# A change to a kernel

A Trainium2 kernel in raw Bass. Each change is traced through the code before it is run; then its result is given, and at the end why.

## The inputs

From the reference program:

~~~python
kernel_name = 'mk_gnn_preln_d4_gnn_r8_1a58f6'
~~~

The reference program's inputs, by name, type and shape:

~~~text
x: float32 [1250, 512]
src: int32 [40000]
dst: int32 [40000]
edge_attr_20: float32 [40000, 20]
edge_attr_4: float32 [40000, 4]
edge_type_32: int32 [40000]
edge_weight: float32 [40000]
edge_weight1: float32 [40000, 1]
L0_gnn_bases: float32 [8, 512, 512]
L0_gnn_w_comp: float32 [32, 8]
L0_gnn_h_bias: float32 [512]
L1_gnn_W1: float32 [512, 512]
L1_gnn_b1: float32 [512]
L1_gnn_W2: float32 [512, 512]
L1_gnn_b2: float32 [512]
L2_gnn_w_in2f_s: float32 [128, 32]
L2_gnn_w_in2f_v: float32 [128, 32]
L2_gnn_W1: float32 [20, 32]
L2_gnn_b1: float32 [32]
L2_gnn_W2: float32 [32, 192]
L2_gnn_b2: float32 [192]
L2_gnn_w_f2o1_s: float32 [64, 128]
L2_gnn_w_f2o1_v: float32 [64, 128]
L2_gnn_w_f2o2_s: float32 [128, 128]
L2_gnn_w_f2o2_v: float32 [128, 128]
L3_gnn_label: int32 [1]
L3_gnn_W1_l: float32 [512, 512]
L3_gnn_W1_r: float32 [512, 512]
L3_gnn_b1: float32 [512]
L3_gnn_W2_l: float32 [512, 512]
L3_gnn_W2_r: float32 [512, 512]
L3_gnn_b2: float32 [512]
~~~

## The kernel

This version passes the check below. Parts that the changes do not touch are left out, as marked.

~~~python
import concourse.bass as bass
from concourse import mybir
from contextlib import ExitStack
P = 128
NODES, FEAT, EDGES = 1250, 512, 40000
BLOCKS = -(-NODES // P)
LAST = NODES - (BLOCKS - 1) * P
HALF = BLOCKS // 2
KIN = FEAT // P
CHUNKS = 320
REAL_CHUNKS = -(-EDGES // P)
TAIL = EDGES - (REAL_CHUNKS - 1) * P
BASES, RELS = 8, 32
WIN = 16
WINDOWS = -(-NODES // WIN)
DSTP = WINDOWS * WIN
AWIN = WIN * BLOCKS
FULL_QUADS = REAL_CHUNKS // 4
REST = REAL_CHUNKS - 4 * FULL_QUADS
RING = 8
QUAD = 4
LAPS = REAL_CHUNKS // (4 * RING)
STEPS = 81
PLACES = STEPS * QUAD
RADIALS = -(-STEPS // QUAD)
SLOTS = RADIALS * QUAD * QUAD * P
ROW = 32
ZROW = 128
FILLS = 6
YCOL, RCUT, DSTC, SRCC = 20, 24, 25, 26
RAD, HID = 20, 32
MSG = 256
PADDST = 4096
LOG2 = 0.6931471805599453
IS3 = 3.0 ** -0.5
EPS = 1e-5
NEAR = 31
RING_H = 4
UPPER_FIRST = [9, 5, 6, 7, 8, 0, 1, 2, 3, 4]
ADJ_ORDER = [9, 0, 5, 1, 6, 2, 7, 3, 8, 4]
ETS = 8
SLICES = CHUNKS // QUAD // ETS
assert EDGES // P + BLOCKS <= PLACES
def rows(n):
    return P if n < BLOCKS - 1 else LAST
class Count:
    def __init__(self):
        self.n = 0
    def up(self):
        self.n = self.n + 1
        return 1
def graph_layers(nc, src, dst, dst_next, etype, norm, attr, x, bases, w_comp, h_bias, g_w1, g_b1, g_w2, g_b2,
# ... lines 53 to 56 left out
    i32, u16 = mybir.dt.int32, mybir.dt.uint16
    ALU, ACT = mybir.AluOpType, mybir.ActivationFunctionType
    h_rows = nc.dram_tensor("h_rows", (NODES, FEAT), f32).ap()
    x1_rows = nc.dram_tensor("x1_rows", (HALF * P, FEAT), f32).ap()
    slots = nc.dram_tensor("slots", (SLOTS, ROW), f32).ap()
    u_rows = nc.dram_tensor("u_rows", (NODES, P), f32).ap()
    ctx = ExitStack()
    with ctx:
        def sb(scope, name, shape, dt):
            return scope.enter_context(nc.sbuf_tensor(name, shape, dt))
        def sem(name):
            return ctx.enter_context(nc.semaphore(name))
# ... lines 69 to 72 left out
        iota_a = sb(ctx, "iota_a", [P, AWIN], f16)
        src_i = sb(ctx, "src_i", [P, CHUNKS], i32)
        dst_i = sb(ctx, "dst_i", [P, CHUNKS], i32)
        acol = sb(ctx, "acol", [P, CHUNKS], f16)
        srclo = sb(ctx, "srclo", [P, CHUNKS], f16)
        win_i = sb(ctx, "win_i", [1, CHUNKS], i32)
        slot_i = sb(ctx, "slot_i", [P, CHUNKS], i32)
        fits = sb(ctx, "fits", [1, 1], i32)
        start_k = sb(ctx, "start_k", [P, BLOCKS + 1], f32)
        idx_s = sb(ctx, "idx_s", [P, 2, QUAD * QUAD], i32)
        stat6 = sb(ctx, "stat6", [P, BLOCKS, 6], f32)
        mv = sb(ctx, "mv", [P, BLOCKS, 2], f32)
# ... lines 85 to 89 left out
        inv = sb(ctx, "inv", [P, BLOCKS], f32)
        epsb = sb(ctx, "epsb", [P, 1], f32)
        iota_w = sb(ctx, "iota_w", [P, WIN], f32)
        sized_i = sb(ctx, "sized_i", [P, 2], i32)
        one_off = sb(ctx, "one_off", [P, 2], f32)
        turn = sb(ctx, "turn", [P, 2], f32)
        z_scope = ExitStack()
        z = sb(z_scope, "z", [P, KIN, BASES, DSTP], f32)
        zk = [z[:, k, :, :].rearrange("p b d -> p (b d)") for k in range(KIN)]
        x_in = zk[KIN - 1][:, 0:BLOCKS * FEAT].rearrange("p (n f) -> p n f", f=FEAT)
        coef_scope = ExitStack()
        coef = sb(coef_scope, "coef", [P, CHUNKS, BASES], f32)
        offs = sb(coef_scope, "offs", [P, CHUNKS], f16)
        part = ExitStack()
        gath = sb(part, "gath", [P, RING, FEAT], f32)
        et_b = sb(part, "et_b", [QUAD * SLICES, ETS * P], bf16)
        et_sel = sb(part, "et_sel", [QUAD * SLICES, SLICES, QUAD, RELS], bf16)
        norm_f = sb(part, "norm_f", [P, CHUNKS], f32)
        wc_blk = sb(part, "wc_blk", [P, QUAD * BASES], f32)
        wc_part = sb(part, "wc_part", [P, 3, QUAD * BASES], bf16)
        rel_id = sb(part, "rel_id", [P, 1], f32)
        pid = sb(part, "pid", [P, 1], f32)
        pid_i = sb(part, "pid_i", [P, 2], i32)
        inside = sb(part, "inside", [P, 1], f32)
        idx = sb(part, "idx", [P, 2, 2 * RING], i32)
        hit = sb(part, "hit", [P, 2, QUAD, WIN], f32)
        shared = ExitStack()
        et_i = sb(shared, "et_i", [QUAD * SLICES, ETS * P], i32)
        shared.close()
        shared = ExitStack()
        et_1 = sb(shared, "et_1", [P, 2, ETS * P], bf16)
        shared.close()
        spread = sb(part, "spread", [P, 2, QUAD, BASES, WIN], f32)
        part.close()
        tmp_a, tmp_b, tmp_i = gath[:, 7, 0:CHUNKS], gath[:, 6, 0:CHUNKS], gath[:, 5, 0:CHUNKS].bitcast(i32)
        win_f, col_id = gath[0:1, 4, 0:CHUNKS], gath[:, 3, 0:P]
        next_i, rising = gath[:, 2, 0:CHUNKS].bitcast(i32), gath[:, 1, 0:CHUNKS]
        coef_scope.close()
        part = ExitStack()
        cnt = sb(part, "cnt", [P, BLOCKS, DSTP], u16)
        base_t = sb(part, "base_t", [P, KIN, FEAT], f32)
        xt = sb(part, "xt", [P, 2, FEAT], f32)
        hot_s = sb(part, "hot_s", [P, QUAD, P], f16)
        hot_d = sb(part, "hot_d", [P, QUAD, AWIN], f16)
        zero_t = sb(part, "zero_t", [P, ZROW], f32)
        att = sb(part, "att", [P, 2, QUAD, ROW], f32)
        part.close()
        z_scope.close()
        sort_t = cnt[:, :, :].rearrange("p s d -> p (s d)").bitcast(f32)
        run_sum, place, blk_f, slot_f, blk_i, in_blk = (sort_t[:, CHUNKS * i:CHUNKS * (i + 1)] for i in range(6))
        blk_i, in_blk = blk_i.bitcast(i32), in_blk[:, 0:CHUNKS // 2].bitcast(bf16)
        x_low = [z[:, 2, m, 0:FEAT] for m in range(HALF)]
        x_add = [z[:, 1, m, 0:FEAT] for m in range(HALF)]
        bias0 = z[:, 2, 5, 0:FEAT]
        deg_part = [z[:, 3, 0, 0:HALF * P], z[:, 3, 1, 0:NODES - HALF * P]]
        x_high = [z[:, 0, j, 0:FEAT] for j in range(5)]
        late = ExitStack()
        shared = ExitStack()
        adj_any = sb(shared, "adj_any", [P, BLOCKS, NODES], f32)
        shared.close()
        adj = sb(late, "adj", [P, BLOCKS, NODES], f32r)
        xs = sb(late, "xs", [P, BLOCKS, FEAT], f32)
        hs = sb(late, "hs", [P, BLOCKS, FEAT], f32r)
        ht = sb(late, "ht", [P, KIN, NODES], f32)
        shared = ExitStack()
        hl = sb(shared, "hl", [P, BLOCKS, FEAT], f32r)
        hr = sb(shared, "hr", [P, RING_H, FEAT], f32)
        shared.close()
        u = sb(late, "u", [P, QUAD, QUAD, P], f32)
        msg = sb(late, "msg", [P, 2, QUAD, MSG], f32)
        hot = sb(late, "hot", [P, 2, QUAD, P], f32)
        soft = sb(late, "soft", [P, 2, QUAD * P], f32)
        hid = sb(late, "hid", [P, 2, QUAD * P], f32)
        wa = sb(late, "wa", [P, KIN, FEAT], f32)
        seg_i = sb(late, "seg_i", [1, PLACES], i32)
        wb = sb(late, "wb", [P, KIN, FEAT], f32)
        b_a = sb(late, "b_a", [P, FEAT], f32)
# ... lines 167 to 174 left out
        py = sb(late, "py", [P, 2, QUAD, 2 * HID], f32)
        vy = sb(late, "vy", [P, QUAD, 3, HID], f32)
        v_sum = sb(late, "v_sum", [P, QUAD, HID], f32)
        sw = sb(late, "sw", [P, QUAD, HID], f32)
        src_of = sb(late, "src_of", [P, 2, QUAD * QUAD, 1], i32)
        at_t = sb(late, "at_t", [P, QUAD * P], f32)
        iota_h = sb(late, "iota_h", [P, P], f32)
# ... lines 182 to 195 left out
        ps_all = ctx.enter_context(nc.psum_tensor("ps", [P, 8, 512], f32))
        ps = [ps_all[:, i, :] for i in range(8)]
        acc = ps_all[:, 3:8, :].rearrange("p i n -> p (i n)")
        def semaphores(names):
            return [sem(n) for n in names.split()]
# ... lines 201 to 216 left out
        g_idx, g_gath, g_spread, g_pe, g_add, edges_done = semaphores(
            "g_idx g_gath g_spread g_pe g_add edges_done")
        in_ok, rank_pe, rank_ok, cnt_zero = semaphores("in_ok rank_pe rank_ok cnt_zero")
        hot_ok, a_pe, a_add, ga_hot, ga_pe, ga_add, cnt_done = semaphores(
            "hot_ok a_pe a_add ga_hot ga_pe ga_add cnt_done")
        tile_pe, half_pe, o_free, o_done, att_ok = semaphores(
            "tile_pe half_pe o_free o_done att_ok")
# ... lines 224 to 230 left out
        dve_o, act_o = semaphores("dve_o act_o")
        ld_w1, ld_mu, ld_w3, ld_w4, ld_w5, ld_next, split_ok = semaphores("ld_w1 ld_mu ld_w3 ld_w4 ld_w5 ld_next split_ok")
        RANK_PACE = HALF - 1
        COUNTS, FIRST_COUNT = HALF + 2, BLOCKS
        TURN = (5, 4)
        OCT = 2 * QUAD
        OCTS = REAL_CHUNKS // OCT
        LOW_OCT, LOW_STEP = ((BASES + 2) * KIN + 3 - FIRST_COUNT) * COUNTS // OCT, 2
        LAST_ORDER = [HALF - 1, 0, 1, 2, 3]
        assert REAL_CHUNKS == OCTS * OCT + 1 and LOW_OCT + HALF * LOW_STEP < OCTS
        assert FIRST_COUNT + -(-REAL_CHUNKS // COUNTS) <= (2 * BASES - 1) * KIN
        REAL_QUADS = -(-REAL_CHUNKS // QUAD)
        ATT_DONE = [16 * len([t for t in range(REAL_CHUNKS) if t // QUAD % 2 == par]) for par in range(2)]
        def steps(eng, n, first, last, body, skip=0):
            for i in range(skip, first):
                body(i)
            with eng.Fori(first, n - last) as i:
                body(i)
            for i in range(n - last, n):
                body(i)
        def valid(st):
            return not isinstance(st, int) or 0 <= st < STEPS
        def message_steps(eng, body):
            for st in range(-QUAD, 8):
                body(st, st // QUAD, st % 2, st % 8)
            with eng.Fori(1, STEPS // 8) as i:
                for s8 in range(8):
                    body(i * 8 + s8, i * 2 + s8 // QUAD, s8 % 2, s8)
            for st in range(STEPS // 8 * 8, STEPS):
                body(st, st // QUAD, st % 2, st % 8)
        def more(r):
            return not isinstance(r, int) or r < RADIALS
        def loaded(r, rpar):
            return (r - rpar) * 8 + 16
        def lap16(st, s):
            return 2 * (st - s) + 16 * (s // 8) + 16
        def in_reg(eng, value):
            return value if isinstance(value, int) else eng.to_reg(value)
        def after(eng, s, value):
            if not isinstance(value, int) or value > 0:
                eng.wait_ge(s, value)
        block = ctx.enter_context(nc.Block())
        @block.sync
        def _(sp):
# ... lines 275 to 297 left out
            def attributes(g, par, lap):
                after(sp, st_att[par], 16 * QUAD * lap)
                sp.dma_start(att[:, par, :, :], attr[:, bass.ds(g * QUAD, QUAD), :]).then_inc(ld_att[par], 16)
            def attribute_pair(i):
                for par in range(2):
                    attributes(2 * i + par, par, i)
# ... lines 304 to 306 left out
            for par in range(2):
                sp.wait_ge(st_att[par], ATT_DONE[par])
            sp.wait_ge(cnt_zero, 2)
            for c in range(QUAD):
                h = slice(HID * c, HID * (c + 1))
                sp.dma_start(w1_blk[HID * c:HID * c + RAD, h], m_w1).then_inc(ld_mp, 16)
                sp.dma_start(w2_blk[h, P * c:P * (c + 1)], m_w2).then_inc(ld_mp, 16)
                sp.dma_start(b1_c[h, :], m_b1).then_inc(ld_mp, 16)
            sp.dma_start(b2_f[:, 0, :], m_b2.to_broadcast([3, P])).then_inc(ld_mp, 16)
            def sorted_quad(qn, par):
                if not isinstance(qn, int) or qn >= 2:
                    sp.wait_ge(u_in[QUAD - 1], 64 * (qn - 1))
                    sp.wait_ge(t_pe, qn - 1)
                    sp.wait_ge(y_ok, qn - 1)
                sp.dma_start(at[:, par, :, :, :].rearrange("p s c w -> p (s c w)"),
                             slots[bass.ds(qn * QUAD * QUAD * P, QUAD * QUAD * P), :].rearrange(
                                 "(p t) w -> p (t w)", p=P)).then_inc(ld_at[par], 16)
# ... lines 324 to 334 left out
            for t, w in ((b_a, s_b1), (b_b, s_b2)):
                sp.dma_start(t[:, :], w.to_broadcast([P, FEAT])).then_inc(ld_w3, 16)
            def sorted_pair(i):
                for par in range(2):
                    sorted_quad(2 * i + par, par)
# ... lines 340 to 351 left out
        def _(act):
            def normed_rows(k, i, n, src_t, to):
                r = rows(n)
                act.wait_ge(ln_rs, BLOCKS * k + i + 1)
                return nc.scalar.activation(to, src_t[0:r, n, :], ACT.Relu, bias=nmr[0:r, n:n + 1], scale=rstd[0:r, n:n + 1])
            def std_of(k, i, n):
                r = rows(n)
                act.wait_ge(ln_stat, BLOCKS * k + i + 1)
                nc.scalar.activation(std[0:r, n:n + 1], mv[0:r, n, 1:2], ACT.Sqrt, bias=epsb[0:r, :]).then_inc(ln_std, 1)
            def row_slot(q, n):
                after(act, tr_pe, q - RING_H + 1)
                return hr[0:rows(n), q % RING_H, :]
            def evacuate_transposed(q, n):
                r = rows(n)
                act.wait_ge(tr_pe, q + 1)
                nc.scalar.activation(ht[:, :, n * P:n * P + r],
                                     ps[TURN[q % 2]][:, :].rearrange("p (k c) -> p k c", k=KIN)[:, :, 0:r], ACT.Copy)\
                    .then_inc(ht_ok, 1)
            def upper_part(p, n, scale=1.0):
                r = rows(n)
                act.wait_ge(lin_pe, p + 1)
                nc.scalar.activation(hs[0:r, n, :], ps[6 + p % 2][0:r, :], ACT.Copy, scale=scale).then_inc(hi_ok, 1)
            act.wait_ge(const, 1)
            def clear(to, n):
                nc.scalar.activation(to, epsb[:, :].to_broadcast([P, n]), ACT.Copy, scale=0.0).then_inc(z_zero_a, 1)
            clear(zk[3][:, BLOCKS * FEAT:BASES * DSTP], BASES * DSTP - BLOCKS * FEAT)
            clear(zk[2][:, 0:BASES * DSTP // 2], BASES * DSTP // 2)
            for n in range(BLOCKS + 1):
                if n < BLOCKS:
                    std_of(0, n, n)
                if n == 1:
                    act.wait_ge(ld_wc, 16 * QUAD)
                    nc.scalar.activation(wc_part[:, 0, :], wc_blk[:, :], ACT.Copy).then_inc(wc_up, 1)
                if n:
                    normed_rows(0, n - 1, n - 1, x_in, x_in[0:rows(n - 1), n - 1, :]).then_inc(ln_h, 1)
                if n == 1:
                    act.wait_ge(wc_low, 1)
                    nc.scalar.activation(wc_part[:, 1, :], wc_blk[:, :], ACT.Copy).then_inc(wc_up, 1)
            clear(zk[2][:, BASES * DSTP // 2:], BASES * DSTP // 2)
            act.wait_ge(st_h, 16 * BLOCKS)
            clear(x_in.rearrange("p n f -> p (n f)"), BLOCKS * FEAT)
            act.wait_ge(edges_done, 1)
            def base_tile(use, k):
                if use:
                    act.wait_ge(tile_pe, (use - 1) * KIN + k + 1)
                act.dma_start(base_t[:, k, :], bases[use % BASES, k * P:(k + 1) * P, :]).then_inc(ld_base[k], 16)
            for use in range(BASES + 1):
                for k in range(KIN):
                    base_tile(use, k)
                if use == 1:
                    for k in range(2):
                        act.dma_start(w1_t[k], g_w1[k * P:(k + 1) * P, :]).then_inc(ld_w1, 16)
            for m in range(HALF):
                if m < HALF - 1:
                    act.wait_ge(half_pe, m + 1)
                else:
                    act.wait_ge(tile_pe, BASES * KIN)
                nc.scalar.activation(x_low[m], ps[m], ACT.Copy).then_inc(o_free, 1)
            act.dma_start(bias0, h_bias.to_broadcast([P, FEAT])).then_inc(ld_bias, 16)
            for k in range(KIN):
                base_tile(BASES + 1, k)
                act.dma_start(x_add[k], x[k * P:(k + 1) * P, :]).then_inc(ld_xl, 16)
            act.dma_start(x_add[HALF - 1], x[(HALF - 1) * P:HALF * P, :]).then_inc(ld_xl, 16)
            for k in range(KIN):
                base_tile(BASES + 2, k)
                m = HALF + k
                act.dma_start(x_high[m - HALF], x[m * P:m * P + P, :]).then_inc(ld_xh, 16)
            m = BLOCKS - 1
            act.dma_start(x_high[m - HALF][0:LAST, :], x[m * P:m * P + LAST, :]).then_inc(ld_xh, 16)
            for k in range(KIN):
                base_tile(BASES + 3, k)
            for k in range(2, KIN):
                act.dma_start(w1_t[k], g_w1[k * P:(k + 1) * P, :]).then_inc(ld_w1, 16)
            for use in range(BASES + 4, 2 * BASES):
                for k in range(KIN):
                    base_tile(use, k)
            for m in range(HALF):
                act.wait_ge(o_done, m + 1)
# ... lines 430 to 433 left out
            for i in range(BLOCKS + 4):
# ... lines 435 to 441 left out
                if 5 <= i < BLOCKS:
                    act.wait_ge(o_done, BLOCKS)
                    s = UPPER_FIRST[i - HALF]
                    nc.scalar.activation(adj[:, s, :], cnt[:, s, 0:NODES], ACT.Copy).then_inc(adj_act, 1)
                if i >= 4:
                    n = UPPER_FIRST[i - 4]
# ... lines 448 to 452 left out
                    if i == 4:
                        act.dma_start(wb[:, :, :], g_w2.rearrange("(k p) f -> p k f", p=P)).then_inc(ld_w12, 16)
                        for t, w in ((b_a, g_b1), (b_b, g_b2)):
                            act.dma_start(t[:, :], w.to_broadcast([P, FEAT])).then_inc(ld_w12, 16)
            act.wait_ge(adj_ok, BLOCKS)
            act.dma_start(ws_t[:, :], m_ws).then_inc(ld_mu, 16)
# ... lines 459 to 468 left out
            for n in range(BLOCKS + 2):
# ... lines 470 to 474 left out
                if n >= 2:
                    m = n - 2
                    r = rows(m)
                    act.wait_ge(u_pe, m + 1)
                    nc.scalar.activation(u_out[0:r, m, :], ps[6 + m % 2][0:r, 0:P], ACT.Copy, scale=scale_b)\
                        .then_inc(u_ev, 1)
                    act.wait_ge(u_ev, m + 1)
                    act.dma_start(u_rows[m * P:m * P + r, :], u_out[0:r, m, :]).then_inc(st_u, 16)
            def radial(st, r, par, s8):
# ... lines 484 to 493 left out
                if more(r + 1) and s8 % QUAD == 0:
                    act.wait_ge(t_pe, r + 2)
                    after(act, h_pe, r + 1)
                    nc.scalar.activation(at_t[:, :], ps[2][:, :], ACT.Copy).then_inc(t_act, 1)
                if more(r + 1) and s8 % QUAD == 1:
                    act.wait_ge(h_pe, r + 2)
# ... lines 500 to 502 left out
                    act.wait_ge(act_o, 2 * (r + 1) + 1)
                    nc.scalar.activation(soft[:, 0, :], soft[:, 0, :], ACT.Exp, scale=-1.0).then_inc(act_o, 1)
                if more(r + 1) and s8 % QUAD == 2:
                    act.wait_ge(act_o, 2 * (r + 1) + 2)
# ... lines 507 to 512 left out
            for i in range(0, HALF, 2):
                nc.scalar.activation(agg[:, i * 512:(i + 1) * 512], ps[3 + i], ACT.Copy).then_inc(agg_ok, 1)
            act.wait_ge(ld_mq, 16 * 5)
            scale_f = (2 * HID) ** -0.5
            n_o = Count()
            n_o.n = 2 * RADIALS
            for n in range(-2, BLOCKS + 4):
# ... lines 520 to 527 left out
                if 0 <= n - 1 < BLOCKS:
# ... lines 529 to 533 left out
                    act.wait_ge(act_o, n_o.n)
                    nc.scalar.activation(rstd[0:r, m:m + 1], std[0:r, m:m + 1], ACT.Exp, scale=-0.5).then_inc(ln_std, 1)
                if 0 <= n + 1 < BLOCKS:
                    m = n + 1
# ... lines 538 to 565 left out
            for n in range(BLOCKS):
                upper_part(3 * BLOCKS + n, n)
        @block.gpsimd
        def _(pool):
            nc.gpsimd.iota(pid_i[:, 0:1], pattern=[[0, 1]], base=0, channel_multiplier=1)
            nc.gpsimd.iota(pid[:, :], pattern=[[0, 1]], base=0, channel_multiplier=1,
                           allow_small_or_imprecise_dtypes=True)
            nc.gpsimd.iota(col_id, pattern=[[1, P]], base=0, channel_multiplier=0,
                           allow_small_or_imprecise_dtypes=True)
            nc.gpsimd.iota(iota_a[:, :], pattern=[[1, AWIN]], base=0, channel_multiplier=0,
                           allow_small_or_imprecise_dtypes=True)
            nc.gpsimd.iota(iota_w[:, :], pattern=[[1, WIN]], base=0, channel_multiplier=0,
                           allow_small_or_imprecise_dtypes=True)
            nc.gpsimd.memset(ones[:, :], 1.0)
            nc.gpsimd.memset(ones_b[:, :], 1.0)
            nc.gpsimd.memset(epsb[:, :], EPS)
            nc.gpsimd.memset(slot_i[:, :], 0)
            nc.gpsimd.memset(wc_blk[:, :], 0.0).then_inc(const, 1)
            nc.gpsimd.iota(et_sel[:, :, :, :], pattern=[[QUAD, SLICES], [1, QUAD], [0, RELS]], base=0,
                           channel_multiplier=-1, allow_small_or_imprecise_dtypes=True).then_inc(row_ok, 1)
            pool.wait_ge(fit_ok, 1)
            nc.gpsimd.memset(zk[0], 0.0).then_inc(z_zero, 1)
            nc.gpsimd.memset(zk[1], 0.0).then_inc(z_zero, 1)
            pool.wait_ge(st_h, 16 * BLOCKS)
            def gather_lap(i, par, first, chunks=2 * RING):
                at_chunk = i * 4 * RING + par * 2 * RING
                nc.gpsimd.tensor_copy(idx[:, par, :], src_i[:, bass.ds(at_chunk, 2 * RING)]).then_inc(idx_ok, 1)
                indexed = in_reg(pool, i * 2 + par + 1)
                for c in range(chunks):
# ... lines 595 to 598 left out
                    if c == 0:
                        pool.wait_ge(idx_ok, indexed)
                    nc.gpsimd.indirect_dma_start(
                        out=gath[:, c % RING, :], out_offset=None, in_=h_rows,
                        in_offset=bass.IndirectOffsetOnAxis(ap=idx[:, par, c:c + 1], axis=0))\
                        .then_inc(gathered[c % RING], 16)
            with pool.If(pool.value_load(fits[0:1, 0:1], min_val=0, max_val=1) == 1):
                for par in range(2):
                    gather_lap(0, par, par == 0)
                with pool.Fori(1, LAPS) as i:
                    for par in range(2):
                        gather_lap(i, par, False)
                gather_lap(LAPS, 0, False)
                gather_lap(LAPS, 1, False, REAL_CHUNKS - LAPS * 4 * RING - 2 * RING)
            with pool.Else():
                with pool.Fori(0, REAL_CHUNKS) as c:
                    used = in_reg(pool, c * WINDOWS + 1)
                    pool.wait_ge(fit_ok, 1)
                    pool.wait_ge(g_add, used)
                    nc.gpsimd.tensor_copy(idx[:, 0, 0:1], src_i[:, bass.ds(c, 1)]).then_inc(g_idx, 1)
                    indexed = in_reg(pool, c + 1)
                    pool.wait_ge(fit_ok, 1)
                    pool.wait_ge(g_idx, indexed)
                    nc.gpsimd.indirect_dma_start(
                        out=gath[:, 0, :], out_offset=None, in_=h_rows,
                        in_offset=bass.IndirectOffsetOnAxis(ap=idx[:, 0, 0:1], axis=0)).then_inc(g_gath, 16)
            pool.wait_ge(edges_done, 1)
            nc.gpsimd.memset(zero_t[:, :], 0.0).then_inc(zero_ok, 1)
            pool.wait_ge(rank_ok, 1)
            nc.gpsimd.memset(cnt[:, :, :].rearrange("p s d -> p (s d)").bitcast(i32), 0).then_inc(cnt_zero, 1)
            pool.wait_ge(st_zero, 16 * FILLS)
            def scatter_quad(g, g8, lap, rows_of=(P,) * QUAD):
                par, turn_of, at_quad = g8 % 2, g8 // QUAD, g8 % QUAD
                if at_quad == 0:
                    nc.gpsimd.tensor_copy(idx_s[:, turn_of, :], slot_i[:, bass.ds(g * QUAD, QUAD * QUAD)]).then_inc(att_ok, 1)
                    copied = in_reg(pool, lap * 2 + turn_of + 1)
                    pool.wait_ge(st_zero, 16 * FILLS)
                    pool.wait_ge(att_ok, copied)
                loaded = in_reg(pool, lap * 64 + g8 // 2 * 16 + 16)
                pool.wait_ge(rank_ok, 1)
                pool.wait_ge(ld_att[par], loaded)
                for c, r in enumerate(rows_of):
                    nc.gpsimd.indirect_dma_start(
                        out=slots, out_offset=bass.IndirectOffsetOnAxis(
                            ap=idx_s[0:r, turn_of, at_quad * QUAD + c:at_quad * QUAD + c + 1], axis=0),
                        in_=att[0:r, par, c, :], in_offset=None).then_inc(st_att[par], 16)
            with pool.Fori(0, REAL_QUADS // 8) as i:
                for g8 in range(8):
                    scatter_quad(i * 8 + g8, g8, i)
            for g in range(REAL_QUADS // 8 * 8, REAL_QUADS):
                scatter_quad(g, g % 8, g // 8, (P,) * QUAD if g < FULL_QUADS else (TAIL,))
            pool.wait_ge(adj_ok, BLOCKS)
            for par in range(2):
                pool.wait_ge(st_att[par], ATT_DONE[par])
            nc.gpsimd.iota(iota_h[:, :], pattern=[[1, P]], base=0, channel_multiplier=0,
                           allow_small_or_imprecise_dtypes=True)
            nc.gpsimd.memset(w1_blk[:, :], 0.0)
            nc.gpsimd.memset(w2_blk[:, :], 0.0).then_inc(cnt_zero, 1)
            pool.wait_ge(st_u, 16 * BLOCKS)
            def gather_dst(st, par, s8):
# ... lines 659 to 663 left out
                after(pool, m_ok, used)
                at_i = at[:, s8 // QUAD, s8 % QUAD, :, :].bitcast(i32)
                for c in range(QUAD):
                    nc.gpsimd.indirect_dma_start(
                        out=u[:, s8 % QUAD, c, :], out_offset=None, in_=u_rows,
                        in_offset=bass.IndirectOffsetOnAxis(ap=at_i[:, c, DSTC:DSTC + 1], axis=0))\
# ... lines 670 to 678 left out
        def _(pe):
            mm = nc.tensor.matmul
            pe.wait_ge(const, 2)
            pe.wait_ge(win_out, 1)
            mm(ps[5][:, 0:CHUNKS], ones[0:1, :], win_f, start=True, stop=True).then_inc(win_pe, 1)
            pe.wait_ge(cnt_in, 1)
            mm(ps[6][0:1, 0:1], inside[:, 0:1], ones[:, 0:1], start=True, stop=True).then_inc(cnt_pe, 1)
            def spread_types(i):
                j, half = i // 2, i % 2
                mm(ps[3 + half][:, :], et_sel[:, j, :, :].rearrange("p q r -> p (q r)"), et_b[:, half * 4 * P:(half + 1) * 4 * P],
                   start=True, stop=True).then_inc(et_pe, 1)
# ... lines 690 to 709 left out
            def add_edges(bank, h_slot, s_of):
                for k in range(KIN):
                    last = mm(bank[:, k * P:(k + 1) * P], gath[:, h_slot, k * P:(k + 1) * P],
                              s_of.rearrange("p b d -> p (b d)"), start=True, stop=True)
                return last
            def edge_ring(i, first, chunks=RING):
                for slot in range(chunks):
                    if slot % QUAD == 0:
                        pe.wait_ge(spread_ok, i * 2 + slot // QUAD + 1)
                    pe.wait_ge(gathered[slot], i * 16 + 16)
                    if not first:
                        pe.wait_ge(z_add, i * RING + slot - RING + 2)
                    add_edges(ps[slot], slot, spread[:, slot // QUAD, slot % QUAD, :, :]).then_inc(z_pe, 1)
# ... lines 723 to 734 left out
                def transpose_rows(q, n, vectors=False):
                    r = rows(n)
                    pe.wait_ge(h_row, q + 1)
                    after(pe, ht_ok, q - 1)
                    bank, h = ps[TURN[q % 2]], hr[0:r, q % RING_H, :]
                    for k in range(KIN):
                        part = h[:, k - 1 + P:FEAT:3] if vectors and k else h[:, k * P:(k + 1) * P]
                        last = nc.tensor.transpose(bank[:, k * P:k * P + r], part, ident[0:r, 0:r])
                    last.then_inc(tr_pe, 1)
                def product(p, q, n, w):
                    r = rows(n)
                    pe.wait_ge(ht_ok, q + 1)
                    after(pe, split_ok, p - 1)
                    for k in range(KIN):
                        last = mm(ps[6 + p % 2][0:r, :], ht[:, k, n * P:n * P + r], w[k], start=(k == 0), stop=(k == KIN - 1))
                    last.then_inc(lin_pe, 1)
                def aggregate(lap, n, bank, order=range(BLOCKS)):
                    r = rows(n)
                    for i, s in enumerate(order):
                        if n == 0:
                            if lap == 0:
                                pe.wait_ge(adj_ok, i + 1)
                            pe.wait_ge(split_ok, lap * BLOCKS + (UPPER_FIRST.index(s) if lap == 0 else i) + 1)
                        for part in (upper, lower):
                            last = mm(bank[0:r, :], graph[0:rows(s), s, n * P:n * P + r], part[0:rows(s), s, :],
                                      start=(i == 0 and part is upper), stop=(i == BLOCKS - 1 and part is lower))
                    last.then_inc(agg_pe, 1)
                def weight(t):
                    return [t[:, k, :] for k in range(KIN)]
# ... lines 764 to 785 left out
                def u_product(n):
                    r = rows(n)
                    pe.wait_ge(ht_ok, 2 * BLOCKS + n + 1)
                    if n == 0:
                        pe.wait_ge(split_ok, 2 * BLOCKS)
                    after(pe, u_ev, n - 1)
                    for j in range(4):
                        last = mm(ps[6 + n % 2][0:r, j * HID:(j + 1) * HID], ht[:, j, n * P:n * P + r],
                                  (ws_t if j == 0 else wv_t)[:, :], start=True, stop=True)
                    last.then_inc(u_pe, 1)
# ... lines 796 to 811 left out
                def load_places(ap):
                    return nc.values_load_multi_w_load_instructions(
                        ap, engines=[mybir.EngineType.PE], min_val=0, max_val=MSG * (BLOCKS - 1),
                        skip_runtime_bounds_check_because="counted on the chip")[1]
# ... lines 816 to 909 left out
            def rank(k):
                pe.wait_ge(in_ok, k + 1)
                mm(ps[5][:, 0:CHUNKS], below[:, :], in_blk, start=True, stop=True)
                mm(ps[6][:, 0:CHUNKS], ones_b[:, :], in_blk, start=True, stop=True).then_inc(rank_pe, 1)
            def count(t):
                pe.wait_ge(hot_ok, t + 1)
                if t >= 2:
                    pe.wait_ge(a_add, t)
                mm(ps[5 + t % 2][:, 0:AWIN], hot_s[:, t % QUAD, :], hot_d[:, t % QUAD, :], start=True, stop=True)\
                    .then_inc(a_pe, 1)
            def degrees():
                pe.wait_ge(cnt_done, 1)
                for n in range(BLOCKS):
                    r = rows(n)
                    part_of, a = deg_part[n // HALF], n % HALF * P
                    last = mm(ps[7][0:r, n:n + 1], part_of[:, a:a + r], ones[:, 0:1], start=True, stop=True)
                last.then_inc(deg_pe, 1)
            def base_products(between):
                pe.wait_ge(edges_done, 1)
                between(-1)
                def product_of(half, b, k, j):
                    n = half * HALF + j
                    return mm(ps[j][0:rows(n), :], z[:, k, b, n * P:n * P + rows(n)], base_t[:, k, :],
                              start=(b == 0 and k == 0), stop=(b == BASES - 1 and k == KIN - 1))
                for use in range(2 * BASES - 1):
                    half, b = use // BASES, use % BASES
                    for k in range(KIN):
                        pe.wait_ge(ld_base[k], 16 * (use + 1))
                        for j in range(HALF):
                            if half and b == 0 and k == 0:
# ... lines 940 to 954 left out
            def rank_and_count(i):
                if (i + 1) % RANK_PACE == 0 and (i + 1) // RANK_PACE < BLOCKS:
                    rank((i + 1) // RANK_PACE)
                tile, j = i // HALF, i % HALF
                t = (tile - FIRST_COUNT) * COUNTS
                if tile >= FIRST_COUNT:
                    for c in range(t + j * COUNTS // HALF, t + (j + 1) * COUNTS // HALF):
                        if c < REAL_CHUNKS:
                            count(c)
# ... lines 964 to 976 left out
        def _(dve):
# ... lines 978 to 981 left out
                def stats(i):
                    if i < BLOCKS:
                        n = order[i]
                        ready(n)
                        v.bn_stats(stat6[0:rows(n), n, :], src_t[0:rows(n), n, :]).then_inc(dve_o, n_v.up())
                        at_stat[i] = n_v.n
                    if 1 <= i < BLOCKS + 1:
                        n, r = order[i - 1], rows(order[i - 1])
                        dve.wait_ge(dve_o, at_stat[i - 1])
                        v.bn_aggr(mv[0:r, n, :], stat6[0:r, n, :]).then_inc(ln_stat, 1)
# ... lines 992 to 1014 left out
            dve.wait_ge(ld_tab, 32)
            v.tensor_scalar(win_f, dst_i[0:1, :], 0.0, float(DSTP - WIN), ALU.max, ALU.min).then_inc(win_out, 1)
            v.tensor_scalar(win_i[0:1, :], dst_i[0:1, :], 0.0, float(DSTP - WIN), ALU.max, ALU.min)
            v.tensor_scalar(tmp_i, src_i[:, :], P - 1, None, ALU.bitwise_and).then_inc(dve_o, n_v.up())
# ... lines 1019 to 1022 left out
            dve.wait_ge(win_pe, 1)
            v.tensor_tensor(tmp_a, dst_i[:, :], ps[5][:, 0:CHUNKS], ALU.subtract).then_inc(dve_o, n_v.up())
            dve.wait_ge(dve_o, n_v.n)
            v.tensor_scalar(offs[:, :], tmp_a, -1.0, float(WIN), ALU.max, ALU.min)
# ... lines 1027 to 1051 left out
            def split_weights():
                dve.wait_ge(wc_up, 1)
                v.tensor_tensor(wc_blk[:, :], wc_blk[:, :], wc_part[:, 0, :], ALU.subtract).then_inc(wc_low, 1)
            def split_rest():
                dve.wait_ge(wc_low, 1)
                dve.wait_ge(wc_up, 2)
                v.tensor_tensor(wc_part[:, 2, :], wc_blk[:, :], wc_part[:, 1, :], ALU.subtract).then_inc(wc_ok, 1)
                dve.wait_ge(ld_norm, 16)
# ... lines 1060 to 1074 left out
            def beside(i):
                if i == 2:
                    split_weights()
                if i >= 3:
                    coefficients(i - 3)
                if i == 4:
                    split_rest()
# ... lines 1082 to 1084 left out
            def load4(ap, most):
                return nc.values_load_multi_w_load_instructions(
                    ap, engines=[mybir.EngineType.DVE], min_val=0, max_val=most,
                    skip_runtime_bounds_check_because="clamped or counted on the chip")[1]
            def make_hit(g, par):
                v.tensor_tensor(hit[:, par, :, :], iota_w[:, :].unsqueeze(1).broadcast_to([P, QUAD, WIN]),
                                offs[:, bass.ds(g * QUAD, QUAD)].unsqueeze(2).broadcast_to([P, QUAD, WIN]),
                                ALU.is_equal).then_inc(hit_ok, 1)
            def make_spread(g, par):
                dve.wait_ge(hit_ok, g + 1)
                v.tensor_tensor(spread[:, par, :, :, :],
                                hit[:, par, :, :].unsqueeze(2).broadcast_to([P, QUAD, BASES, WIN]),
                                coef[:, bass.ds(g * QUAD, QUAD), :].unsqueeze(3).broadcast_to([P, QUAD, BASES, WIN]),
                                ALU.mult).then_inc(spread_ok, 1)
            def add_chunk(t, bank, w):
                dve.wait_ge(z_pe, t + 1)
                dve.wait_ge(z_add, t + 1)
                zw = z[:, :, :, bass.ds(w, WIN)]
                v.tensor_tensor(zw, zw, bank[:, :].rearrange("p (k b d) -> p k b d", k=KIN, b=BASES), ALU.add)\
                    .then_inc(z_add, 1)
            def add_quad(g, par, further, chunks=QUAD):
                w = load4(win_i[0:1, bass.ds(g * QUAD, QUAD)], DSTP - WIN)
                for q in range(chunks):
                    if q == 3 and further:
                        dve.wait_ge(z_pe, g * QUAD + QUAD)
                        make_spread(g + 2, par)
                    add_chunk(g * QUAD + q, ps[par * QUAD + q], w[q])
                    if q == 0 and further:
                        make_hit(g + 2, par)
# ... lines 1114 to 1154 left out
            dve.wait_ge(dve_o, n_v.n)
            v.memset(blk_f[:, REAL_CHUNKS:CHUNKS], -1.0)
            v.memset(blk_f[TAIL:P, REAL_CHUNKS - 1:REAL_CHUNKS], -1.0)
            v.memset(slot_f, 0.0).then_inc(dve_o, n_v.up())
            for k in range(BLOCKS):
                dve.wait_ge(dve_o, n_v.n)
                v.tensor_scalar(in_blk, blk_f, float(k), None, ALU.is_equal).then_inc(in_ok, 1)
                dve.wait_ge(rank_pe, k + 1)
                v.tensor_tensor_scan(run_sum, ones[:, 0:1].to_broadcast([P, CHUNKS]), ps[6][:, 0:CHUNKS],
                                     start_k[:, k:k + 1], ALU.mult, ALU.add).then_inc(dve_o, n_v.up())
                dve.wait_ge(dve_o, n_v.n)
                v.tensor_scalar(sized_i[:, 0:1], run_sum[:, CHUNKS - 1:CHUNKS], P - 1.0, None, ALU.add)\
                    .then_inc(dve_o, n_v.up())
                v.tensor_tensor(place, run_sum, ps[5][:, 0:CHUNKS], ALU.add).then_inc(dve_o, n_v.up())
                dve.wait_ge(dve_o, n_v.n - 1)
                v.tensor_scalar(sized_i[:, 1:2], sized_i[:, 0:1], 7, 7, ALU.logical_shift_right, ALU.logical_shift_left)\
                    .then_inc(dve_o, n_v.up())
                dve.wait_ge(dve_o, n_v.n - 1)
                v.tensor_tensor(place, place, in_blk, ALU.mult).then_inc(dve_o, n_v.up())
                dve.wait_ge(dve_o, n_v.n - 1)
                v.tensor_copy(start_k[:, k + 1:k + 2], sized_i[:, 1:2]).then_inc(dve_o, n_v.up())
                dve.wait_ge(dve_o, n_v.n - 1)
                v.tensor_tensor(slot_f, slot_f, place, ALU.add).then_inc(dve_o, n_v.up())
            dve.wait_ge(dve_o, n_v.n)
            low_bits, high_bits = place.bitcast(i32), run_sum.bitcast(i32)
            v.tensor_copy(blk_i, slot_f).then_inc(dve_o, n_v.up())
            dve.wait_ge(dve_o, n_v.n)
            v.tensor_scalar(low_bits, blk_i, P - 1, 4, ALU.bitwise_and, ALU.logical_shift_left)
            v.tensor_scalar(high_bits, blk_i, 11, 11, ALU.logical_shift_right, ALU.logical_shift_left)
            v.tensor_scalar(blk_i, blk_i, 7, QUAD * QUAD - 1, ALU.logical_shift_right, ALU.bitwise_and).then_inc(dve_o, n_v.up())
            dve.wait_ge(dve_o, n_v.n)
            v.tensor_tensor(low_bits, low_bits, high_bits, ALU.bitwise_or).then_inc(dve_o, n_v.up())
            dve.wait_ge(dve_o, n_v.n)
            v.tensor_tensor(slot_i[:, :], low_bits, blk_i, ALU.bitwise_or).then_inc(rank_ok, 1)
            def make_hot(t, slot):
                v.tensor_scalar(hot_s[:, slot, :], iota_a[:, 0:P], srclo[:, bass.ds(t, 1)], None, ALU.is_equal)
                v.tensor_scalar(hot_d[:, slot, :], iota_a[:, :], acol[:, bass.ds(t, 1)], None, ALU.is_equal)\
                    .then_inc(hot_ok, 1)
            def count_oct(g, further=OCT, chunks=OCT):
                w = load4(win_i[0:1, bass.ds(g * OCT, OCT)], DSTP - WIN)
                for q in range(chunks):
                    t = g * OCT + q
                    dve.wait_ge(a_pe, t + 1)
                    dve.wait_ge(a_add, t + 1)
                    cw = cnt[:, :, bass.ds(w[q], WIN)]
                    v.tensor_tensor(cw, cw, ps[5 + q % 2][:, 0:AWIN].rearrange("p (d s) -> p s d", s=BLOCKS), ALU.add)\
                        .then_inc(a_add, 1)
                    if q < further:
                        make_hot(t + QUAD, q % QUAD)
            def take_low(m):
                r = rows(HALF + m)
                dve.wait_ge(o_free, HALF)
                dve.wait_ge(ld_xl, 16 * HALF)
                dve.wait_ge(ld_xh, 16 * HALF)
                dve.wait_ge(ld_bias, 16)
                v.tensor_tensor(x_low[m], x_low[m], x_add[m], ALU.add).then_inc(low_ok, 1)
                v.tensor_tensor(x_high[m][0:r, :], x_high[m][0:r, :], bias0[0:r, :], ALU.add).then_inc(bias_ok, 1)
                dve.wait_ge(low_ok, m + 1)
                v.tensor_tensor(x_low[m], x_low[m], bias0, ALU.add).then_inc(o_done, 1)
            def sum_blocks():
                for i, (a, b) in enumerate(((0, HALF * P), (HALF * P, NODES))):
                    last = v.tensor_reduce(deg_part[i], cnt[:, :, a:b].rearrange("p s d -> p d s"),
                                           mybir.AxisListType.X, ALU.add)
                last.then_inc(cnt_done, 1)
            shared_waits = n_v.n
            def layers(graph, near):
                n_v.n = shared_waits
                def lower_part(p, n, scale=None):
                    r = rows(n)
                    bank, up = ps[6 + p % 2][0:r, :], hs[0:r, n, :].bitcast(f32)
                    dve.wait_ge(hi_ok, p + 1)
                    if scale is None:
                        v.tensor_tensor(hl[0:r, n, :], bank, up, ALU.subtract).then_inc(split_ok, 1)
                    else:
                        v.scalar_tensor_tensor(hl[0:r, n, :], bank, scale, up, ALU.mult, ALU.subtract).then_inc(split_ok, 1)
                def scaled(n):
                    return dis[0:rows(n), n:n + 1]
# ... lines 1232 to 1234 left out
                def degrees():
                    dve.wait_ge(deg_pe, 1)
                    v.tensor_copy(deg[:, 0:BLOCKS - 1], ps[7][:, 0:BLOCKS - 1])
                    v.tensor_copy(deg[0:LAST, BLOCKS - 1:BLOCKS], ps[7][0:LAST, BLOCKS - 1:BLOCKS]).then_inc(deg_ok, 1)
                    dve.wait_ge(deg_ok, 1)
                    v.tensor_scalar(inv[:, :], deg[:, :], 1.0, None, ALU.max).then_inc(dve_o, n_v.up())
                    dve.wait_ge(dve_o, n_v.n)
                    v.reciprocal(inv[:, :], inv[:, :])
                def taken(n):
                    r = rows(n)
                    if n >= HALF:
                        dve.wait_ge(half_pe, HALF + UPPER_FIRST.index(n))
                        v.tensor_tensor(xs[0:r, n, :], ps[n - HALF][0:r, :], x_high[n - HALF][0:r, :], ALU.add)\
                            .then_inc(o_done, 1)
                        dve.wait_ge(o_done, HALF + UPPER_FIRST.index(n) + 1)
                    else:
                        dve.wait_ge(ld_x1, 16)
                def early_lower(i):
                    if i == 3:
                        degrees()
                    if i == 7:
                        dve.wait_ge(deg_sq, 1)
                        v.reciprocal(dis[:, :], dis[:, :]).then_inc(dis_ok, 1)
                        dve.wait_ge(dis_ok, 1)
                    if i >= 8:
                        lower_part(i - 8, UPPER_FIRST[i - 8], scaled(UPPER_FIRST[i - 8]))
                layernorm(1, xs, taken, between=early_lower, order=UPPER_FIRST)
                for s in range(HALF):
# ... lines 1263 to 1265 left out
                    if not near:
                        v.tensor_copy(graph[:, above, :], cnt[:, above, 0:NODES]).then_inc(dve_o, n_v.up())
                        dve.wait_ge(dve_o, n_v.n)
                    diag = graph[0:r, above, above * P:above * P + r]
                    v.tensor_tensor(diag, diag.bitcast(f32), ident[0:r, 0:r], ALU.add).then_inc(adj_ok, 1)
                    v.tensor_copy(graph[:, s, :], cnt[:, s, 0:NODES]).then_inc(dve_o, n_v.up())
                    lower_part(HALF + s, UPPER_FIRST[HALF + s], scaled(UPPER_FIRST[HALF + s]))
                    dve.wait_ge(dve_o, n_v.n)
                    diag = graph[0:P, s, s * P:(s + 1) * P]
                    v.tensor_tensor(diag, diag.bitcast(f32), ident[:, :], ALU.add).then_inc(adj_ok, 1)
                def add_bias(read):
                    dve.wait_ge(h_row, read)
                    for n in range(BLOCKS):
                        r = rows(n)
                        last = v.tensor_tensor(xs[0:r, n, :], xs[0:r, n, :], b_b[0:r, :], ALU.add)
                    last.then_inc(dve_o, n_v.up())
                    dve.wait_ge(dve_o, n_v.n)
# ... lines 1283 to 1304 left out
                def second(n):
                    r = rows(n)
                    dve.wait_ge(agg_pe, BLOCKS + n + 1)
                    v.scalar_tensor_tensor(xs[0:r, n, :], ps[(BLOCKS + n) % 4][0:r, :], scaled(n), xs[0:r, n, :],
                                           ALU.mult, ALU.add).then_inc(out_ok, 1)
                    dve.wait_ge(out_ok, BLOCKS + n + 1)
# ... lines 1311 to 1343 left out
                def slot_words(rpar, a, b):
                    return at[:, rpar, :, :, :].rearrange("p s c w -> p (s c) w")[:, :, a:b]
# ... lines 1346 to 1426 left out
                for lay in range(2):
# ... lines 1428 to 1443 left out
                    if lay == 0:
                        for n in range(BLOCKS):
                            lower_part(3 * BLOCKS + n, n)
            dve.wait_ge(cnt_zero, 1)
            with dve.If(fit == 1):
                v.memset(turn[:, 1:2], 0.0).then_inc(a_add, 1)
# ... lines 1450 to 1487 left out
def kernel(x, src, dst, edge_attr_20, edge_attr_4, edge_type_32, edge_weight, edge_weight1, L0_gnn_bases, L0_gnn_w_comp,
# ... lines 1489 to 1494 left out
    def by_chunks(a, fill=0):
        a = np.asarray(a).reshape(EDGES, -1)
        pad = np.full((CHUNKS * P - EDGES, a.shape[1]), fill, a.dtype)
        return np.concatenate([a, pad]).reshape(CHUNKS, P, -1).transpose(1, 0, 2)
# ... lines 1499 to 1519 left out
    for name, a in arrays.items():
        a = np.ascontiguousarray(a)
        ins[f"in_{name}_dram"] = a
        args[name] = nc.dram_tensor(f"in_{name}_dram", a.shape, mybir.dt.from_np(a.dtype), kind="ExternalInput").ap()
    args["out"] = nc.dram_tensor("out_0_dram", (NODES, FEAT), mybir.dt.float32, kind="ExternalOutput").ap()
# ... lines 1525 to 1528 left out
~~~

## The check

Each version is built for the chip and then run in the instruction-level simulator with its race detector on. The run must end, and the outputs must be finite and agree with the reference within bounds. A version can fail by a data race, a semaphore race, a deadlock, NaN or inf, wrong values, a read of memory that it has not written, or a refusal by the build. The simulator fills memory that was never written with NaN and refuses most reads of bytes that still belong to an earlier tile.

## Change 1, to the kernel above

~~~diff
--- before.py
+++ after.py
@@ -136,6 +136,7 @@
         part.close()
         z_scope.close()
         sort_t = cnt[:, :, :].rearrange("p s d -> p (s d)").bitcast(f32)
+        SORTED = 6 * CHUNKS
         run_sum, place, blk_f, slot_f, blk_i, in_blk = (sort_t[:, CHUNKS * i:CHUNKS * (i + 1)] for i in range(6))
         blk_i, in_blk = blk_i.bitcast(i32), in_blk[:, 0:CHUNKS // 2].bitcast(bf16)
         x_low = [z[:, 2, m, 0:FEAT] for m in range(HALF)]
@@ -398,6 +399,9 @@
             for use in range(BASES + 1):
                 for k in range(KIN):
                     base_tile(use, k)
+                if use == 0:
+                    nc.scalar.activation(sort_t[:, SORTED:], epsb[:, :].to_broadcast([P, BLOCKS * DSTP // 2 - SORTED]),
+                                         ACT.Copy, scale=0.0).then_inc(cnt_zero, 1)
                 if use == 1:
                     for k in range(2):
                         act.dma_start(w1_t[k], g_w1[k * P:(k + 1) * P, :]).then_inc(ld_w1, 16)
@@ -625,7 +629,6 @@
             pool.wait_ge(edges_done, 1)
             nc.gpsimd.memset(zero_t[:, :], 0.0).then_inc(zero_ok, 1)
             pool.wait_ge(rank_ok, 1)
-            nc.gpsimd.memset(cnt[:, :, :].rearrange("p s d -> p (s d)").bitcast(i32), 0).then_inc(cnt_zero, 1)
             pool.wait_ge(st_zero, 16 * FILLS)
             def scatter_quad(g, g8, lap, rows_of=(P,) * QUAD):
                 par, turn_of, at_quad = g8 % 2, g8 // QUAD, g8 % QUAD
@@ -1186,6 +1189,9 @@
             v.tensor_tensor(low_bits, low_bits, high_bits, ALU.bitwise_or).then_inc(dve_o, n_v.up())
             dve.wait_ge(dve_o, n_v.n)
             v.tensor_tensor(slot_i[:, :], low_bits, blk_i, ALU.bitwise_or).then_inc(rank_ok, 1)
+            dve.wait_ge(rank_ok, 1)
+            v.memset(sort_t[:, 0:SORTED], 0.0).then_inc(dve_o, n_v.up())
+            dve.wait_ge(dve_o, n_v.n)
             def make_hot(t, slot):
                 v.tensor_scalar(hot_s[:, slot, :], iota_a[:, 0:P], srclo[:, bass.ds(t, 1)], None, ALU.is_equal)
                 v.tensor_scalar(hot_d[:, slot, :], iota_a[:, :], acol[:, bass.ds(t, 1)], None, ALU.is_equal)\
~~~

### Trace

1. Hunks, in order.
 - The allocation part adds `SORTED = 6 * CHUNKS`, which is 1920.
 - ACT gains, at `use == 0`, an activation that writes `sort_t[:, SORTED:]` from `epsb` and increments `cnt_zero`.
 - Pool loses the memset of all of `cnt` and its `cnt_zero` increment.
 - DVE gains, after the `rank_ok` increment, a wait on it, a memset of `sort_t[:, 0:SORTED]` with a `dve_o` increment, and a wait.

2. Shapes. WINDOWS is 79, DSTP is 1264, and `cnt` holds 10 × 1264 = 12640 u16, or 25280 bytes per partition. `sort_t` is therefore 6320 fp32 words. DVE clears words 0..1919. ACT clears 1920..6319, which is 4400 words, and `BLOCKS * DSTP // 2 - SORTED` = 6320 − 1920 = 4400. The halves meet exactly and zero words are zero u16 pairs, so `cnt` is completely cleared.

3. Operand legality. The ACT output is fp32 in SBUF at byte 7680, a multiple of 4. Its input is the same broadcast form that `clear` uses. EPS × 0.0 is 0. `epsb` was written by Pool before `const`, and ACT did `act.wait_ge(const, 1)`. The input is written and finite.

4. Does ACT overwrite live bytes of the edge phase? Counting from the end of `z`, `coef` covers 0..10239, `offs` 10240..10879, and `gath` 10880..27263. ACT writes 7680..25279, so it hits all three. ACT has executed `act.wait_ge(edges_done, 1)` first. PE takes that same semaphore as permission to read the finished `z`. Each `add_chunk` waits `z_pe` at t+1, which the chunk's last matmul increments after it reads `gath[slot]`; the gather was awaited through `gathered[slot]`. `coef` and `offs` are read by DVE to make `hit` and `spread`, before those matmuls. The increment of `edges_done` is not printed; with its meaning as finished `z`, the old readers are all behind it.

5. Does ACT collide with the sort on DVE, now running at the same time? The six slices end at 320 × 6 = 1920; `in_blk` is narrowed inside words 1600..1919. PE reads only `in_blk` there. The printed sort writes go to these slices, `start_k`, `sized_i` and `slot_i`. ACT begins at word 1920, so the bytes are disjoint. Part of the sort setup (1114 to 1154) is left out and is not guessed at. `base_t` starts at 25280, just past ACT's last byte, so the base DMAs do not overlap either.

6. Does the DVE memset race with a reader? `rank(k)` on PE reads `in_blk`, and DVE waits `rank_pe` at k+1, up to 10 for k = 9. The last reader of `low_bits` and `blk_i` is the instruction that increments `rank_ok`, and DVE waits for it. Pool reads `slot_i`, outside `sort_t`. The Trainium skill warns that VectorE's per-op DRAIN alone does not make a same-engine read-after-write safe; both waits are present, and the memset completes before counting.

7. Does counting start before ACT's part is clear? DVE retains `dve.wait_ge(cnt_zero, 1)` ahead of `dve.If(fit == 1)`, so both arms are covered. The first `count_oct` reads `cnt` only afterwards.

8. Can a wrong increment meet that wait? `cnt_zero` now has ACT's increment and Pool's after `w2_blk`. Pool's second follows `pool.wait_ge(adj_ok, BLOCKS)`. `adj_ok` comes from DVE in `layers`, after DVE passed the wait. So value 1 can come only from ACT, and SP's wait for 2 needs both. The order is fixed.

9. The removed Pool memset. `pool.wait_ge(rank_ok, 1)` remains, as do the `st_zero` waits; no wait left with it. Pool's next work touches `slot_i`, `idx_s`, `slots` and `att`, none in `cnt`.

10. Deadlock? ACT's new activation needs only `edges_done`, already passed, and follows the four first base DMAs. PE can proceed on `ld_base`. Tile 1 is issued a few microseconds later. DVE's memset needs its own increments only. No cycle appears.

11. Does one more `dve_o` shift a literal? `n_v.up()` adds one to the count, the wait uses `n_v.n`, and `shared_waits = n_v.n` is taken afterwards, so both calls of `layers` inherit it. Printed waits on `dve_o` are computed from the counter or from `at_stat`, recorded earlier.

12. Weighing. The riskiest access is ACT's write over old `gath` and `coef` bytes while the sort runs; `act.wait_ge(edges_done, 1)` and the boundary at word 1920 close it. `dve.wait_ge(cnt_zero, 1)` closes the later use. No fault was found, and the forecast is a pass, with the unseen `edges_done` increment and sort setup as the remaining doubt.

Verdict before the run: it passes the check (chance of passing: 90 in 100).

### Result

The version passed the check. It also gave the right result on a Trainium2 chip.

## Why change 1 passed

A near version failed with a data race:

~~~text
RaceCondition: Single-core race (core 0)
WRITE(slot_i) without proper synchronization with prior op READ(slot_i) which is Pool instruction #353, but this WRITE is only synchronized with Pool instructions through #342.
Prior Instruction I-1885 :  PL TensorCopy out=[dt.int32@idx_s_set:[[32, 128], [1, 16]]] in=[dt.int32@slot_i_set:R[Pool_tmp_1892][[320, 128], [1, 16]]]  update:S[att_ok]++1
Current Instruction I-10595 : DVE TensorTensor wait:S[dve_o]>=109 out=[dt.int32@slot_i_set:[[320, 128], [1, 320]]] in=[dt.int32@cnt_set+320:[[6320, 128], [1, 320]], dt.int32@cnt_set+1280:[[6320, 128], [1, 320]]] op=AluOpType.bitwise_or  update:S[rank_ok]++1
~~~

From that version to this one:

~~~diff
--- before.py
+++ after.py
@@ -629,4 +629,5 @@
             pool.wait_ge(edges_done, 1)
             nc.gpsimd.memset(zero_t[:, :], 0.0).then_inc(zero_ok, 1)
+            pool.wait_ge(rank_ok, 1)
             pool.wait_ge(st_zero, 16 * FILLS)
             def scatter_quad(g, g8, lap, rows_of=(P,) * QUAD):
~~~

The place where this could most easily have broken is the first trip of `scatter_quad`. With `at_quad == 0`, Pool copies `slot_i` into `idx_s` before the function reaches its own `pool.wait_ge(rank_ok, 1)`. That inner wait therefore cannot protect the copy. The protection is the separate `pool.wait_ge(rank_ok, 1)` above the function, which the change keeps while removing the `cnt` memset that followed it. DVE increments `rank_ok` on the `bitwise_or` that writes `slot_i`.

The near version differs only in lacking that outer wait. Its message names the pair: Pool I-1885, the TensorCopy from `slot_i` to `idx_s`, and DVE I-10595, the `bitwise_or` into `slot_i`. Pool #353 had read, while DVE was synchronized with Pool only through #342. `st_zero` counts the fills and does not show that the ranks in `slot_i` are written. The deciding rule is the message's: a write needs an ordering against the other engine's read.

The clearing itself also holds. Words 0..1919 are cleared by DVE after `rank_ok`, words 1920..6319 by ACT after `edges_done`, and `dve.wait_ge(cnt_zero, 1)` joins them before counting.

The trace in hindsight. The forecast was right. Recounted: `cnt` has 6320 words, ACT clears 4400 of them from byte 7680, and `base_t` begins at byte 25280. Step 9 decided the near risk by noting that `pool.wait_ge(rank_ok, 1)` remains, but it did not say why it matters: the `idx_s` copy precedes the inner wait. Step 6 mentions the `slot_i` read only as lying outside `sort_t`.

Steps 4, 5 and 11 rest partly on left-out lines: the `edges_done` increment, the sort setup and the calls of `layers`. The pass shows no race there in the simulator, and the chip run gave the right result.

To carry over. When an instruction is removed from a queue after a wait, check which later reads still need that wait. A wait inside a following helper protects only what comes after it there, not a copy issued before it.
